# SBUF re-layout of the graph-attention kernel: fewer weight slots, shared places for x, adjacency chunks and layernorm scratch, double-buffered transpose blocks, mask reloads moved to the scalar queue

A Trainium2 kernel in raw Bass, reviewed for correctness before it was run.

## The reference

~~~python
import numpy as np
import jax
import jax.numpy as jnp
def _softmax(x, axis=-1):
    return jax.nn.softmax(x, axis=axis)
def _gelu(x):
    return jax.nn.gelu(x, approximate=True)
def _silu(x):
    return jax.nn.silu(x)
def _sigmoid(x):
    return jax.nn.sigmoid(x)
def _layernorm(x, axis=-1, eps=1e-05):
    m = jnp.mean(x, axis=axis, keepdims=True)
    v = jnp.var(x, axis=axis, keepdims=True)
    return (x - m) / jnp.sqrt(v + eps)
def _scatter_add(tgt, idx, src, axis=0):
    return tgt.at[idx].add(src)
def _segment_sum(src, seg, n):
    return jax.ops.segment_sum(src, seg, n)
kernel_name = 'mk_adj_resnorm_d1_adj_r2_cd0312'
def setup_inputs(seed: int=0):
    np.random.seed(seed)
    _w = jnp.asarray
    def _rec_inputs():
        import jax
        import jax.numpy as jnp
        _gk = jax.random.key(seed)
        x = -0.000929 + 1 * jax.random.normal(jax.random.fold_in(_gk, 1), (2048, 256), jnp.float32)
        _a = jax.random.bernoulli(jax.random.fold_in(_gk, 2), 0.00390625, (2048, 2048))
        _af = _a.astype(jnp.float32)
        _af = _af * jax.random.uniform(jax.random.fold_in(_gk, 3), (2048, 2048), jnp.float32, 0.05, 5.22011)
        adj = _af
        return (x, adj)
    x, adj = _rec_inputs()
    def _L0_gnn_setup():
        import jax, jax.numpy as jnp
        import numpy as np
        N = 1024
        HID = 256
        H = 8
        key = jax.random.key(seed)
        ks = jax.random.split(key, 8)
        x = jax.random.normal(ks[0], (N, HID), dtype=jnp.float32)
        sp = jax.random.normal(ks[1], (N, N), dtype=jnp.float32)
        zero_mask = jax.random.uniform(ks[2], (N, N)) < 0.2
        spatial_encoding = jnp.where(zero_mask, 0.0, sp)
        edge_encoding = jax.random.normal(ks[3], (N, N), dtype=jnp.float32)
        s = 1.0 / np.sqrt(HID)
        Wq = jax.random.normal(ks[4], (HID, HID * H), dtype=jnp.float32) * s
        Wk = jax.random.normal(ks[5], (HID, HID * H), dtype=jnp.float32) * s
        Wv = jax.random.normal(ks[6], (HID, HID * H), dtype=jnp.float32) * s
        Wout = jax.random.normal(ks[7], (HID * H, HID), dtype=jnp.float32) * (1.0 / np.sqrt(HID * H))
        return {'x': x, 'spatial_encoding': spatial_encoding, 'edge_encoding': edge_encoding, 'Wq': Wq, 'Wk': Wk, 'Wv': Wv, 'Wout': Wout}
    _L0_gnn_all = _L0_gnn_setup()
    _L0_gnn_in = {k: v for k, v in _L0_gnn_all.items() if k in ('Wq', 'Wk', 'Wv', 'Wout')}
    del _L0_gnn_all
    return {'x': x, 'adj': adj, 'L0_gnn_Wq': _L0_gnn_in['Wq'], 'L0_gnn_Wk': _L0_gnn_in['Wk'], 'L0_gnn_Wv': _L0_gnn_in['Wv'], 'L0_gnn_Wout': _L0_gnn_in['Wout']}
def reference(x, adj, L0_gnn_Wq, L0_gnn_Wk, L0_gnn_Wv, L0_gnn_Wout):
    import jax
    import jax.numpy as jnp
    def _L0_gnn_ref(x, spatial_encoding, edge_encoding, Wq, Wk, Wv, Wout):
        import jax, jax.numpy as jnp
        import numpy as np
        N = 1024
        HID = 256
        H = 8
        n, d = x.shape
        h = Wq.shape[1] // d
        scale = d ** (-0.5)
        q = (x @ Wq).reshape(h, n, d)
        k = (x @ Wk).reshape(h, n, d)
        v = (x @ Wv).reshape(h, n, d)
        a = jnp.einsum('hnd,hmd->hnm', q, k) * scale
        a = a + spatial_encoding + edge_encoding
        mask = spatial_encoding == 0.0
        a = jnp.where(mask, -1000000.0, a)
        a = jax.nn.softmax(a, axis=-1)
        a = jnp.where(mask, 0.0, a)
        out = jnp.einsum('hnm,hmd->hnd', a, v)
        out = out.transpose(1, 0, 2).reshape(n, h * d)
        return out @ Wout
    x = _layernorm(x + _L0_gnn_ref(x, adj, adj, L0_gnn_Wq, L0_gnn_Wk, L0_gnn_Wv, L0_gnn_Wout), axis=-1)
    return x
_drawn_inputs = setup_inputs
def setup_inputs(seed=0):
    import zlib
    import numpy as np
    out = dict(_drawn_inputs(seed))
    spreads = {}
    factors = {}
    for name, (base, spread) in spreads.items():
        noise = np.random.default_rng([zlib.crc32(name.encode()), seed]).standard_normal(out[name].shape)
        drawn = base * np.exp(spread * noise) if base else spread * noise
        out[name] = jnp.asarray(drawn.astype(out[name].dtype))
    for name, factor in factors.items():
        out[name] = (out[name] * factor).astype(out[name].dtype)
    return out
~~~

## The kernel before

This version passed the check below.

~~~python
from contextlib import ExitStack
import concourse.bass as bass
from concourse import mybir
F32 = mybir.dt.float32
F32R = mybir.dt.float32r
U8 = mybir.dt.uint8
ALU = mybir.AluOpType
ACT = mybir.ActivationFunctionType
AX_X = mybir.AxisListType.X
P = 128
BANK = 512
HI, LO = 0, 1
BIG = 2.0 ** 100
FLOOR = -1.0e6
NO_FLOOR = -(2.0 ** 120)
LOWEST = -3.0e38
EPS = 1e-5
QUAD, QUADS = 32, 4
LAG = 3
RING = 6
SLOTS = 6
def graph_attention_layernorm(nc, x, adj, wq, wk, wv, wout, out):
    N, D = x.shape
    H = wq.shape[1] // D
    C = N // (N // H)
    R = N // H
    KC = D // P
    HALVES = R // P
    TILES = C * HALVES
    BANKS = N // BANK
    TPB = BANK // P
    CHUNKS = N // P
    ALL = H * TILES
    SCALE = float(D) ** -0.5
    assert C == H and KC == 2 and HALVES == 2 and BANKS == 4 and BANK == KC * R and TILES == 16
    with ExitStack() as ctx:
        def sem(name):
            return ctx.enter_context(nc.semaphore(name))
        def sbuf(name, shape, dt=F32, where=ctx):
            return where.enter_context(nc.sbuf_tensor(name, shape, dt))
        m_dram = nc.dram_tensor("m_dram", [TILES, P, N], F32, kind="Internal").ap()
        y_acc = sbuf("y_acc", [P, TILES, D])
        ident = sbuf("ident", [P, P])
        k_split = sbuf("k_split", [P, 2, KC, N], F32R)
        v_split = sbuf("v_split", [P, CHUNKS, 2, D], F32R)
        q_split = [sbuf(f"q_split{i}", [P, 2, KC, R], F32R) for i in range(2)]
        vt_split = [sbuf(f"vt_split{i}", [P, 2, KC, R], F32R) for i in range(2)]
        before = ExitStack()
        raw_places = []
        for i in range(SLOTS + 1):
            sbuf(f"high_place{i}", [P, KC, D], where=before)
            raw_places.append(sbuf(f"raw_w{i}", [P, KC, D], where=before))
        raw_slot, raw_wout = raw_places[:SLOTS], raw_places[SLOTS]
        before.close()
        w_slot = [sbuf(f"w_slot{i}", [P, 2, KC, D], F32R) for i in range(SLOTS)]
        w_out = sbuf("w_out", [P, 2, KC, D], F32R)
        x_t = sbuf("x_t", [P, 2, KC, R], F32R)
        raw_x = sbuf("raw_x", [P, HALVES, D])
        m_sb = [sbuf(f"m_sb{i}", [P, N]) for i in range(2)]
        t_p = sbuf("t_p", [P, N])
        blocks = sbuf("blocks", [P, N])
        p_turned = sbuf("p_turned", [P, N])
        p_split = [sbuf(f"p_split{i}", [P, 2, N], F32R) for i in range(2)]
        adj_chunk = [sbuf(f"adj_chunk{i}", [P, BANK]) for i in range(2)]
        zero_mark = sbuf("zero_mark", [P, BANK], U8)
        small = sbuf("small", [P, 180])
        taken = [0]
        def part_of_small(n):
            taken[0] += n
            return small[:, taken[0] - n:taken[0]]
        maxima = part_of_small(TILES * (BANKS + 1)).rearrange("p (t b) -> p t b", t=TILES)
        neg_max, row_sum, floor_exp, rdenom, count, no_mask = (part_of_small(TILES) for _ in range(6))
        chunk_count = part_of_small(BANKS)
        ln = adj_chunk[0]
        bn = ln[:, 0:6]
        mean_var = ln[:, 8:8 + 2 * TILES].rearrange("p (t s) -> p t s", s=2)
        var_eps, std, rstd, newton, inv = (ln[:, 64 + i * TILES:64 + (i + 1) * TILES] for i in range(5))
        y_bank = [ctx.enter_context(nc.psum_tensor(f"y_bank{i}", [P, BANK], F32)) for i in range(2)]
        bank = [ctx.enter_context(nc.psum_tensor(f"bank{i}", [P, BANK], F32)) for i in range(RING)]
        ident_filled, ident_ready = sem("ident_filled"), sem("ident_ready")
        x_loaded = sem("x_loaded")
        w_loaded = [sem(f"w_loaded{i}") for i in range(SLOTS)]
        w_hi, w_lo = sem("w_hi"), sem("w_lo")
        wout_loaded, wout_hi, wout_lo = sem("wout_loaded"), sem("wout_hi"), sem("wout_lo")
        y_init = sem("y_init")
        projected, proj_hi = sem("projected"), sem("proj_hi")
        scores_done = sem("scores_done")
        emptied = [sem(f"emptied{i}") for i in range(RING)]
        max_ready, exp_done, floor_done = sem("max_ready"), sem("exp_done"), sem("floor_done")
        turned = sem("turned")
        shuffled = [sem(f"shuffled{i}") for i in range(QUADS)]
        p_hi, p_lo = sem("p_hi"), sem("p_lo")
        denom_ready, rdenom_ready = sem("denom_ready"), sem("rdenom_ready")
        y_done, y_half, y_added = sem("y_done"), sem("y_half"), sem("y_added")
        adj_loaded = [sem(f"adj_loaded{i}") for i in range(2)]
        marked, m_chunk, counted, floor_part, floors = (sem("marked"), sem("m_chunk"), sem("counted"),
                                                        sem("floor_part"), sem("floors"))
        m_stored = sem("m_stored")
        m_loaded = [sem(f"m_loaded{i}") for i in range(2)]
        bn_ready, mv_ready, ln_var, ln_std = sem("bn_ready"), sem("mv_ready"), sem("ln_var"), sem("ln_std")
        ln_step, normed, stored = sem("ln_step"), sem("normed"), sem("stored")
        adj_rows = adj.rearrange("(f p c) j -> c f p j", f=HALVES, c=C)
        x_tokens = x.rearrange("(f p c) e -> f p c e", f=HALVES, c=C)
        out_tokens = out.rearrange("(f p c) e -> f p c e", f=HALVES, c=C)
        y_tokens = y_acc[:].rearrange("p (c f) e -> p f c e", f=HALVES)
        TERMS = [(a, b, k) for k in range(KC) for a, b in ((HI, HI), (HI, LO), (LO, HI))]
        home, nth, fills = {}, {}, [0] * RING
        def give_home(key):
            r = len(home) % RING
            fills[r] += 1
            home[key] = (r, fills[r])
            if key[0] != "s":
                nth[key] = len(nth)
        w_order = {}
        def in_order(key):
            give_home(key)
            if key[0] in ("k", "q", "vt"):
                w_order[key] = len(w_order)
        VALUES_FROM = LAG
        LAST_Q = 2 * (C - 2)
        TURN_X = LAST_Q + 1
        in_order(("x", 0))
        for tau in range(ALL):
            h, t = divmod(tau, TILES)
            if t == 0:
                for c in range(C):
                    in_order(("k", h, c))
                in_order(("q", h, 0))
            if t == VALUES_FROM:
                for c in range(C + 1):
                    if c < C:
                        in_order(("vt", h, c))
                    if c:
                        in_order(("v", h, c - 1))
            for b in range(BANKS):
                in_order(("s", tau, b))
                if b == 1 and t % 2 == 0 and t <= LAST_Q:
                    in_order(("q", h, t // 2 + 1))
                if b == 1 and t == TURN_X and h + 1 < H:
                    in_order(("x", h + 1))
        w_keys = list(w_order)
        def q_slot(h, c):
            return q_split[(h * C + c) % 2]
        def halves(bank_ap):
            return bank_ap[:].rearrange("p (o r) -> p o r", o=2)
        def place_of(key, part):
            kind, h = key[0], key[1]
            if kind == "x":
                return x_t[:, part]
            if kind == "k":
                return k_split[:, part, :, key[2] * R:(key[2] + 1) * R]
            if kind == "q":
                return q_slot(h, key[2])[:, part]
            if kind == "vt":
                return vt_split[key[2] % 2][:, part]
            return v_split[:, key[2] * HALVES:(key[2] + 1) * HALVES, part, :]
        def w_of(key):
            return w_slot[w_order[key] % SLOTS]
        def rows_of(w, h):
            return w[h * R:(h + 1) * R, :].rearrange("(a p) e -> p a e", p=P)
        def quad(i):
            return slice(i * QUAD, (i + 1) * QUAD)
        def by_chunk(ap):
            return ap.rearrange("p (j i b) -> p j i b", i=QUADS, b=QUAD)
        with nc.Block() as block:
            @block.sync
            def _(sp):
                src = {"k": wk, "q": wq, "vt": wv}
                def load_x(h):
                    if h:
                        sp.wait_ge(projected, nth["x", h - 1] + 1)
                    sp.dma_start(raw_x[:], rows_of(x, h)).then_inc(x_loaded, 16)
                loaded = [0]
                def load_w(upto):
                    while loaded[0] < min(upto, len(w_keys)):
                        n = loaded[0]
                        loaded[0] = n + 1
                        key = w_keys[n]
                        if n >= SLOTS:
                            sp.wait_ge(projected, nth[w_keys[n - SLOTS]] + 1)
                        columns = src[key[0]].rearrange("(k p) n -> p k n", p=P)[:, :, key[2] * D:(key[2] + 1) * D]
                        sp.dma_start(raw_slot[n % SLOTS][:], columns).then_inc(w_loaded[n % SLOTS], 16)
                def load_w_behind(*key):
                    load_w(w_order[key] + SLOTS + 1)
                def load_wout(h):
                    if h:
                        sp.wait_ge(projected, nth["v", h - 1, C - 1] + 1)
                    sp.dma_start(raw_wout[:], rows_of(wout, h)).then_inc(wout_loaded, 16)
                def load_adj(a):
                    if a >= TILES * BANKS:
                        return
                    t, q = divmod(a, BANKS)
                    if a >= 2:
                        sp.wait_ge(m_chunk, a - 1)
                    sp.dma_start(adj_chunk[a % 2][:], adj_rows[t // 2, t % 2][:, q * BANK:(q + 1) * BANK]
                                 ).then_inc(adj_loaded[a % 2], 16)
                def store_m(t):
                    sp.wait_ge(m_chunk, (t + 1) * BANKS)
                    if t:
                        sp.wait_ge(m_stored, 16 * t)
                    sp.dma_start(m_dram[t], m_sb[t % 2][:]).then_inc(m_stored, 16)
                def load_m(tau):
                    sp.wait_ge(max_ready, tau - 1)
                    if tau == TILES:
                        sp.wait_ge(m_stored, 16 * TILES)
                    sp.dma_start(m_sb[tau % 2][:], m_dram[tau % TILES]).then_inc(m_loaded[tau % 2], 16)
                def shuffle(tau, i):
                    if i == 0:
                        sp.wait_ge(turned, tau + 1)
                    if tau:
                        sp.wait_ge(p_lo, 4 * (tau - 1) + i + 1)
                    for j in range(QUADS):
                        sp.dma_start(p_turned[quad(j), i * BANK:(i + 1) * BANK],
                                     blocks[quad(i), j * BANK:(j + 1) * BANK]).then_inc(shuffled[i], 16)
                load_x(0)
                load_w(2)
                load_adj(0)
                load_w(3)
                load_adj(1)
                load_w(SLOTS)
                for a in range(2, BANKS):
                    load_w_behind("k", 0, a - 2)
                    load_adj(a)
                for c in range(2, 6):
                    load_w_behind("k", 0, c)
                load_wout(0)
                for tau in range(ALL + 1):
                    h, t = divmod(tau, TILES)
                    if h == 0:
                        store_m(t)
                        if t == 1:
                            for f in range(HALVES):
                                sp.dma_start(y_tokens[:, f], x_tokens[f]).then_inc(y_init, 16)
                    if TILES <= tau + 1 < ALL:
                        load_m(tau + 1)
                    opens, sums = tau < ALL and t == 0, t == VALUES_FROM
                    if opens:
                        if h:
                            load_wout(h)
                        load_w_behind("k", h, 2)
                    if sums:
                        load_w_behind("vt", h, 1)
                    for i in range(QUADS):
                        if tau:
                            shuffle(tau - 1, i)
                        if h == 0 and t + 1 < TILES:
                            load_adj((t + 1) * BANKS + i)
                        if opens:
                            load_w_behind("k", h, 3 + i)
                        if sums:
                            load_w_behind("vt", h, 2 + i)
                    if opens:
                        load_w_behind("q", h, 0)
                    if sums:
                        load_w_behind("vt", h, C - 1)
                    if tau < ALL and t % 2 == 0 and t <= LAST_Q:
                        load_w_behind("q", h, t // 2 + 1)
                    if t == 1 and h + 1 < H:
                        load_x(h + 1)
                assert loaded[0] == len(w_keys)
                def store_out(first, stop):
                    for f in range(HALVES):
                        sp.dma_start(out_tokens[f][:, first:stop], y_tokens[:, f, first:stop]).then_inc(stored, 16)
                sp.wait_ge(normed, 8)
                store_out(0, 4)
                sp.wait_ge(normed, TILES - 2)
                store_out(4, C - 1)
                for f in range(HALVES):
                    sp.wait_ge(normed, TILES - 1 + f)
                    sp.dma_start(out_tokens[f][:, C - 1], y_tokens[:, f, C - 1]).then_inc(stored, 16)
                sp.wait_ge(stored, 16 * 3 * HALVES)
            @block.tensor
            def _(pe):
                def own(key):
                    r, fill = home[key]
                    if fill > 1:
                        pe.wait_ge(emptied[r], fill - 1)
                    return bank[r]
                def wait_emptied(key):
                    r, fill = home[key]
                    pe.wait_ge(emptied[r], fill)
                def project(key, left, right):
                    dst = own(key)
                    for o in range(2):
                        for i, (a, b, k) in enumerate(TERMS):
                            mm = nc.tensor.matmul(dst[:, o * R:(o + 1) * R], left[:, a, k, o * P:(o + 1) * P],
                                                  right[:, b, k, :], start=(i == 0), stop=(i == len(TERMS) - 1))
                    mm.then_inc(projected, 1)
                def project_x(key):
                    pe.wait_ge(w_lo, w_order[key] + 1)
                    project(key, w_of(key), x_t)
                def turn_x(h):
                    dst = own(("x", h))
                    pe.wait_ge(x_loaded, 16 * (h + 1))
                    for kc in range(KC):
                        for f in range(HALVES):
                            mm = nc.tensor.transpose(dst[:, kc * R + f * P:kc * R + (f + 1) * P],
                                                     raw_x[:, f, kc * P:(kc + 1) * P], ident[:])
                    mm.then_inc(projected, 1)
                def scores(tau, b):
                    h, t = divmod(tau, TILES)
                    f = t % 2
                    dst = own(("s", tau, b))
                    q = q_slot(h, t // 2)
                    if b == 0 and f == 0:
                        wait_emptied(("q", h, t // 2))
                    if t == 0:
                        wait_emptied(("k", h, 2 * b))
                        wait_emptied(("k", h, 2 * b + 1))
                    for i, (a, kk, k) in enumerate(TERMS):
                        mm = nc.tensor.matmul(dst[:], q[:, a, k, f * P:(f + 1) * P],
                                              k_split[:, kk, k, b * BANK:(b + 1) * BANK],
                                              start=(i == 0), stop=(i == len(TERMS) - 1))
                    mm.then_inc(scores_done, 1)
                def values(tau, g):
                    h, t = divmod(tau, TILES)
                    y = y_bank[tau % 2]
                    if g == 0:
                        pe.wait_ge(p_lo, 4 * (tau + 1))
                        if tau >= 2:
                            pe.wait_ge(y_added, tau - 1)
                    if t == 0:
                        wait_emptied(("v", h, 2 * g))
                        wait_emptied(("v", h, 2 * g + 1))
                    for j in range(TPB * g, TPB * (g + 1)):
                        hi, lo = (p_split[tau % 2][:, part, j * P:(j + 1) * P] for part in (HI, LO))
                        first, last = j == 0, j == CHUNKS - 1
                        if first:
                            nc.tensor.matmul(y[:], hi, v_split[:, j].rearrange("p s d -> p (s d)"),
                                             start=True, stop=False)
                        nc.tensor.matmul(y[:, 0:D], lo, v_split[:, j, HI], start=False, stop=False)
                        if not first:
                            mm = nc.tensor.matmul(y[:], hi, v_split[:, j].rearrange("p s d -> p (s d)"),
                                                  start=False, stop=last)
                    if g == BANKS - 1:
                        mm.then_inc(y_done, 1)
                pe.wait_ge(ident_ready, 1)
                turn_x(0)
                wait_emptied(("x", 0))
                for tau in range(ALL + LAG):
                    h, t = divmod(tau, TILES)
                    if tau < ALL and t == 0:
                        if h:
                            wait_emptied(("x", h))
                        for c in range(C):
                            project_x(("k", h, c))
                        project_x(("q", h, 0))
                    if tau < ALL and t == VALUES_FROM:
                        pe.wait_ge(wout_lo, h + 1)
                        for c in range(C + 1):
                            if c < C:
                                project_x(("vt", h, c))
                            if c:
                                wait_emptied(("vt", h, c - 1))
                                project(("v", h, c - 1), vt_split[(c - 1) % 2], w_out)
                    for g in range(BANKS):
                        if tau < ALL:
                            scores(tau, g)
                            if g == 1 and t % 2 == 0 and t <= LAST_Q:
                                project_x(("q", h, t // 2 + 1))
                            if g == 1 and t == TURN_X and h + 1 < H:
                                turn_x(h + 1)
                        if tau >= LAG:
                            values(tau - LAG, g)
            @block.gpsimd
            def _(pool):
                nc.gpsimd.memset(t_p[:, 0:P], 1.0).then_inc(ident_filled, 1)
                pool.wait_ge(ident_filled, 1)
                nc.gpsimd.affine_select(out=ident[:], in_=t_p[:, 0:P], compare_op=ALU.is_equal, fill=0.0, base=0,
                                        pattern=[[-1, P]], channel_multiplier=1).then_inc(ident_ready, 1)
                split = [0]
                def lo_w(upto):
                    while split[0] < min(upto, len(w_keys)):
                        n = split[0]
                        split[0] = n + 1
                        w = w_slot[n % SLOTS]
                        pool.wait_ge(w_hi, n + 1)
                        nc.gpsimd.tensor_tensor(w[:, LO], raw_slot[n % SLOTS][:], w[:, HI].bitcast(F32),
                                                ALU.subtract).then_inc(w_lo, 1)
                def lo_wout(h):
                    pool.wait_ge(wout_hi, h + 1)
                    nc.gpsimd.tensor_tensor(w_out[:, LO], raw_wout[:], w_out[:, HI].bitcast(F32),
                                            ALU.subtract).then_inc(wout_lo, 1)
                def lo_p(tau, i):
                    hi, lo = (by_chunk(p_split[tau % 2][:, part])[:, :, i, :] for part in (HI, LO))
                    pool.wait_ge(p_hi, 4 * tau + i + 1)
                    nc.gpsimd.tensor_tensor(lo, p_turned[:, i * BANK:(i + 1) * BANK].rearrange(
                        "p (j b) -> p j b", b=QUAD), hi.bitcast(F32), ALU.subtract).then_inc(p_lo, 1)
                lo_w(3)
                for tau in range(ALL + LAG):
                    h, t = divmod(tau, TILES)
                    if tau < ALL and t == 0:
                        for c in range(C):
                            lo_w(w_order["k", h, c] + 4)
                            if c % 2 == 1 and tau:
                                lo_p(tau - 2, c // 2)
                        lo_w(w_order["q", h, 0] + 4)
                        lo_wout(h)
                    if tau < ALL and t == VALUES_FROM:
                        for c in range(C):
                            lo_w(w_order["vt", h, c] + 4)
                            if c % 2 == 1:
                                lo_p(tau - 2, c // 2)
                    for i in range(QUADS):
                        if 2 <= tau < ALL + 2 and not (tau < ALL and t in (0, VALUES_FROM)):
                            lo_p(tau - 2, i)
                    if tau < ALL and t % 2 == 0 and t <= LAST_Q:
                        lo_w(w_order["q", h, t // 2 + 1] + 5)
            @block.scalar
            def _(act):
                split = [0]
                def hi_w(upto):
                    while split[0] < min(upto, len(w_keys)):
                        n = split[0]
                        split[0] = n + 1
                        w = w_slot[n % SLOTS]
                        act.wait_ge(w_loaded[n % SLOTS], 16 * (n // SLOTS + 1))
                        nc.scalar.activation(w[:, HI], raw_slot[n % SLOTS][:], ACT.Copy).then_inc(w_hi, 1)
                def hi_wout(h):
                    act.wait_ge(wout_loaded, 16 * (h + 1))
                    nc.scalar.activation(w_out[:, HI], raw_wout[:], ACT.Copy).then_inc(wout_hi, 1)
                def hi_of(key):
                    act.wait_ge(projected, nth[key] + 1)
                    nc.scalar.activation(place_of(key, HI), halves(bank[home[key][0]]), ACT.Copy,
                                         scale=SCALE / 2 if key[0] == "q" else 1.0).then_inc(proj_hi, 1)
                def exp_tile(tau):
                    t = tau % TILES
                    act.wait_ge(max_ready, tau + 1)
                    nc.scalar.activation(t_p[:], t_p[:], ACT.Exp, bias=neg_max[:, t:t + 1], scale=1.0,
                                         accum_out=row_sum[:, t:t + 1]).then_inc(exp_done, 1)
                    nc.scalar.activation(floor_exp[:, t:t + 1], maxima[:, t, BANKS:BANKS + 1], ACT.Exp,
                                         bias=neg_max[:, t:t + 1], scale=1.0).then_inc(floor_done, 1)
                def hi_p(tau, i):
                    if i == 0 and tau >= 2:
                        act.wait_ge(y_done, tau - 1)
                    act.wait_ge(shuffled[i], 64 * (tau + 1))
                    nc.scalar.activation(by_chunk(p_split[tau % 2][:, HI])[:, :, i, :],
                                         p_turned[:, i * BANK:(i + 1) * BANK].rearrange("p (j b) -> p j b", b=QUAD),
                                         ACT.Copy).then_inc(p_hi, 1)
                def sqrt_of(part, tiles):
                    act.wait_ge(ln_var, part + 1)
                    nc.scalar.activation(std[:, tiles], var_eps[:, tiles], ACT.Sqrt).then_inc(ln_std, 1)
                hi_of(("x", 0))
                hi_w(3)
                for tau in range(ALL + LAG):
                    h, t = divmod(tau, TILES)
                    if 1 <= tau <= ALL:
                        exp_tile(tau - 1)
                    if tau < ALL and t == 0:
                        for c in range(C):
                            hi_of(("k", h, c))
                            hi_w(w_order["k", h, c] + 4)
                            if c % 2 == 1 and tau:
                                hi_p(tau - 2, c // 2)
                        hi_of(("q", h, 0))
                        hi_w(w_order["q", h, 0] + 4)
                        hi_wout(h)
                    if tau < ALL and t == VALUES_FROM:
                        for c in range(C + 1):
                            if c < C:
                                hi_of(("vt", h, c))
                                hi_w(w_order["vt", h, c] + 4)
                            if c:
                                hi_of(("v", h, c - 1))
                            if c % 2 == 1:
                                hi_p(tau - 2, c // 2)
                    for i in range(QUADS):
                        if 2 <= tau < ALL + 2 and not (tau < ALL and t in (0, VALUES_FROM)):
                            hi_p(tau - 2, i)
                    if tau < ALL and t % 2 == 0 and t <= LAST_Q:
                        hi_of(("q", h, t // 2 + 1))
                        hi_w(w_order["q", h, t // 2 + 1] + 5)
                    if t == TURN_X and h + 1 < H:
                        hi_of(("x", h + 1))
                sqrt_of(0, slice(0, TILES - 1))
                sqrt_of(1, slice(TILES - 1, TILES))
            @block.vector
            def _(dve):
                def lo_of(key):
                    r = home[key][0]
                    dve.wait_ge(proj_hi, nth[key] + 1)
                    hi = place_of(key, HI).bitcast(F32)
                    if key[0] == "q":
                        nc.vector.scalar_tensor_tensor(out=place_of(key, LO), in0=halves(bank[r]), scalar=SCALE / 2,
                                                       in1=hi, op0=ALU.mult, op1=ALU.subtract
                                                       ).then_inc(emptied[r], 1)
                    else:
                        nc.vector.tensor_tensor(place_of(key, LO), halves(bank[r]), hi, ALU.subtract
                                                ).then_inc(emptied[r], 1)
                def score(tau, b):
                    r, t = home["s", tau, b][0], tau % TILES
                    dve.wait_ge(scores_done, BANKS * tau + b + 1)
                    if b == 0 and tau >= TILES:
                        dve.wait_ge(m_loaded[tau % 2], 16 * (tau // 2 - TILES // 2 + 1))
                    if b == 0 and tau:
                        dve.wait_ge(turned, tau)
                    if tau < TILES:
                        dve.wait_ge(m_chunk, (tau + 1) * BANKS)
                    nc.vector.tensor_tensor_reduce(out=t_p[:, b * BANK:(b + 1) * BANK], in0=bank[r][:],
                                                   in1=m_sb[tau % 2][:, b * BANK:(b + 1) * BANK], scale=2.0,
                                                   scalar=LOWEST, op0=ALU.add, op1=ALU.max,
                                                   accum_out=maxima[:, t, b:b + 1]).then_inc(emptied[r], 1)
                def row_max(tau):
                    t = tau % TILES
                    for b in range(BANKS):
                        r, fill = home["s", tau, b]
                        dve.wait_ge(emptied[r], fill)
                    if tau < TILES:
                        dve.wait_ge(floors, tau + 1)
                    nc.vector.tensor_reduce(neg_max[:, t:t + 1], maxima[:, t], AX_X, ALU.max,
                                            negate=True).then_inc(max_ready, 1)
                def turn(tau):
                    if tau:
                        for i in range(QUADS):
                            dve.wait_ge(shuffled[i], 64 * tau)
                    dve.wait_ge(exp_done, tau + 1)
                    nc.vector.transpose(blocks[:].rearrange("p (q j b) -> p j q b", q=QUADS, b=QUAD),
                                        t_p[:].rearrange("p (j q b) -> p j q b", q=QUADS, b=QUAD)
                                        ).then_inc(turned, 1)
                def denominator(tau):
                    t = tau % TILES
                    dve.wait_ge(floor_done, tau + 1)
                    nc.vector.scalar_tensor_tensor(out=row_sum[:, t:t + 1], in0=floor_exp[:, t:t + 1],
                                                   scalar=count[:, t:t + 1], in1=row_sum[:, t:t + 1],
                                                   op0=ALU.mult, op1=ALU.add).then_inc(denom_ready, 1)
                    dve.wait_ge(denom_ready, tau + 1)
                    nc.vector.reciprocal(rdenom[:, t:t + 1], row_sum[:, t:t + 1]).then_inc(rdenom_ready, 1)
                def add_y(tau):
                    t = tau % TILES
                    y = y_acc[:, t, :]
                    if tau == 0:
                        dve.wait_ge(y_init, 32)
                    dve.wait_ge(rdenom_ready, tau + 1)
                    dve.wait_ge(y_done, tau + 1)
                    nc.vector.scalar_tensor_tensor(out=y, in0=y_bank[tau % 2][:, 0:D], scalar=rdenom[:, t:t + 1], in1=y,
                                                   op0=ALU.mult, op1=ALU.add).then_inc(y_half, 1)
                    dve.wait_ge(y_half, tau + 1)
                    nc.vector.scalar_tensor_tensor(out=y, in0=y_bank[tau % 2][:, D:2 * D], scalar=rdenom[:, t:t + 1],
                                                   in1=y, op0=ALU.mult, op1=ALU.add).then_inc(y_added, 1)
                def build(t, q):
                    a = t * BANKS + q
                    rows = BANK // C
                    dve.wait_ge(adj_loaded[a % 2], 16 * (a // 2 + 1))
                    if a:
                        dve.wait_ge(m_chunk, a)
                    nc.vector.tensor_scalar(zero_mark[:], adj_chunk[a % 2][:], 0.0, None, ALU.is_equal, ALU.add,
                                            accum_out=chunk_count[:, q:q + 1]).then_inc(marked, 1)
                    if q == 0 and t >= 2:
                        dve.wait_ge(m_stored, 16 * (t - 1))
                    dve.wait_ge(marked, a + 1)
                    nc.vector.scalar_tensor_tensor(
                        out=m_sb[t % 2][:].rearrange("p (c r) -> p c r", c=C)[:, :, q * rows:(q + 1) * rows],
                        in0=zero_mark[:].rearrange("p (r c) -> p c r", c=C), scalar=-BIG,
                        in1=adj_chunk[a % 2][:].rearrange("p (r c) -> p c r", c=C),
                        op0=ALU.mult, op1=ALU.add).then_inc(m_chunk, 1)
                    if q == BANKS - 1:
                        nc.vector.tensor_reduce(count[:, t:t + 1], chunk_count, AX_X, ALU.add).then_inc(counted, 1)
                        dve.wait_ge(counted, t + 1)
                        nc.vector.tensor_scalar(no_mask[:, t:t + 1], count[:, t:t + 1], 0.0, NO_FLOOR,
                                                ALU.is_equal, ALU.mult).then_inc(floor_part, 1)
                        dve.wait_ge(floor_part, t + 1)
                        nc.vector.tensor_scalar(maxima[:, t, BANKS:BANKS + 1], no_mask[:, t:t + 1], FLOOR, None,
                                                ALU.add).then_inc(floors, 1)
                def moments(t):
                    dve.wait_ge(y_added, (H - 1) * TILES + t + 1)
                    if t:
                        dve.wait_ge(mv_ready, t)
                    nc.vector.bn_stats(bn, y_acc[:, t, :]).then_inc(bn_ready, 1)
                    dve.wait_ge(bn_ready, t + 1)
                    nc.vector.bn_aggr(mean_var[:, t, :], bn).then_inc(mv_ready, 1)
                def all_vars(part, tiles):
                    dve.wait_ge(mv_ready, tiles.stop)
                    nc.vector.tensor_scalar(var_eps[:, tiles], mean_var[:, tiles, 1], EPS, None,
                                            ALU.add).then_inc(ln_var, 1)
                def inverse_std(part, tiles):
                    dve.wait_ge(ln_std, part + 1)
                    nc.vector.reciprocal(rstd[:, tiles], std[:, tiles]).then_inc(ln_step, 1)
                    dve.wait_ge(ln_step, 5 * part + 1)
                    nc.vector.tensor_tensor(newton[:, tiles], rstd[:, tiles], rstd[:, tiles],
                                            ALU.mult).then_inc(ln_step, 1)
                    dve.wait_ge(ln_step, 5 * part + 2)
                    nc.vector.tensor_tensor(inv[:, tiles], newton[:, tiles], var_eps[:, tiles],
                                            ALU.mult).then_inc(ln_step, 1)
                    dve.wait_ge(ln_step, 5 * part + 3)
                    nc.vector.tensor_scalar(newton[:, tiles], inv[:, tiles], -0.5, 1.5, ALU.mult,
                                            ALU.add).then_inc(ln_step, 1)
                    dve.wait_ge(ln_step, 5 * part + 4)
                    nc.vector.tensor_tensor(inv[:, tiles], newton[:, tiles], rstd[:, tiles],
                                            ALU.mult).then_inc(ln_step, 1)
                    dve.wait_ge(ln_step, 5 * part + 5)
                def normalise(first, stop):
                    for t in range(first, stop):
                        nc.vector.tensor_scalar(y_acc[:, t, :], y_acc[:, t, :], mean_var[:, t, 0:1], inv[:, t:t + 1],
                                                ALU.subtract, ALU.mult).then_inc(normed, 1)
                lo_of(("x", 0))
                for tau in range(ALL + LAG + 1):
                    h, t = divmod(tau, TILES)
                    if tau > LAG:
                        add_y(tau - LAG - 1)
                        if tau - LAG - 1 >= (H - 1) * TILES:
                            moments((tau - LAG - 1) % TILES)
                    if tau < ALL and t == 0:
                        lo_of(("k", h, 0))
                        if tau:
                            lo_of(("k", h, 1))
                            turn(tau - 1)
                        else:
                            build(0, 0)
                            lo_of(("k", h, 1))
                        for c in range(2, C):
                            lo_of(("k", h, c))
                            if tau == 0 and c % 2 == 0:
                                build(0, c // 2)
                        lo_of(("q", h, 0))
                    elif tau < ALL and t == VALUES_FROM:
                        lo_of(("vt", h, 0))
                        turn(tau - 1)
                        for c in range(1, C + 1):
                            if c < C:
                                lo_of(("vt", h, c))
                            lo_of(("v", h, c - 1))
                            if tau < TILES and c % 2 == 0:
                                build(t + 1, c // 2 - 1)
                    elif 1 <= tau <= ALL:
                        turn(tau - 1)
                    for b in range(BANKS):
                        if tau < ALL:
                            score(tau, b)
                            if b == 0 and tau:
                                denominator(tau - 1)
                            if b == 2 and t % 2 == 0 and t <= LAST_Q:
                                lo_of(("q", h, t // 2 + 1))
                            if b == 2 and t == TURN_X and h + 1 < H:
                                lo_of(("x", h + 1))
                            if b == BANKS - 1:
                                row_max(tau)
                            if tau + 1 < TILES and t != VALUES_FROM:
                                build(t + 1, b)
                    if tau == ALL:
                        denominator(tau - 1)
                all_vars(0, slice(0, TILES - 1))
                all_vars(1, slice(TILES - 1, TILES))
                inverse_std(0, slice(0, TILES - 1))
                normalise(0, TILES - 1)
                inverse_std(1, slice(TILES - 1, TILES))
                normalise(TILES - 1, TILES)
_INS = ["x", "adj", "L0_gnn_Wq", "L0_gnn_Wk", "L0_gnn_Wv", "L0_gnn_Wout"]
def kernel(**inputs):
    import numpy as _np
    import concourse.bacc as _bacc
    from concourse.bass_utils import run_bass_kernel_spmd as _run
    nc = _bacc.Bacc("TRN2", target_bir_lowering=False, num_devices=1)
    arrays, args = {}, []
    for name in _INS:
        a = _np.ascontiguousarray(inputs[name])
        arrays[f"in_{name}_dram"] = a
        args.append(nc.dram_tensor(f"in_{name}_dram", a.shape, mybir.dt.from_np(a.dtype), kind="ExternalInput").ap())
    args.append(nc.dram_tensor("out_0_dram", inputs["x"].shape, F32, kind="ExternalOutput").ap())
    graph_attention_layernorm(nc, *args)
    r = _run(nc, [arrays], core_ids=[0])
    return r.results[0]["out_0_dram"]
~~~

## The change

The change frees SBUF so that the 32x32-transposed probabilities can be double-buffered in `blocks`, which lets a tile's transpose run while the previous tile's shuffle DMAs are still reading. The space comes from cutting the weight ring to five slots, placing `raw_x` in the low half of `x_t`, keeping adjacency chunks in the late tiles of `y_acc`, and putting layernorm scratch in `m_sb[0]`. Mask reloads move from the sync queue to the scalar queue, where the preceding `exp_tile` already orders them. The waits for x, late y and the shuffles are adjusted to match.

~~~diff
--- before.py
+++ after.py
@@ -17,9 +17,9 @@
 EPS = 1e-5
 QUAD, QUADS = 32, 4
 LAG = 3
 RING = 6
-SLOTS = 6
+SLOTS = 5
 def graph_attention_layernorm(nc, x, adj, wq, wk, wv, wout, out):
     N, D = x.shape
     H = wq.shape[1] // D
     C = N // (N // H)
@@ -49,20 +49,22 @@
         raw_places = []
         for i in range(SLOTS + 1):
             sbuf(f"high_place{i}", [P, KC, D], where=before)
             raw_places.append(sbuf(f"raw_w{i}", [P, KC, D], where=before))
+        sbuf("high_place_x", [P, HALVES, D], where=before)
+        raw_x = sbuf("raw_x", [P, HALVES, D], where=before)
         raw_slot, raw_wout = raw_places[:SLOTS], raw_places[SLOTS]
         before.close()
         w_slot = [sbuf(f"w_slot{i}", [P, 2, KC, D], F32R) for i in range(SLOTS)]
         w_out = sbuf("w_out", [P, 2, KC, D], F32R)
         x_t = sbuf("x_t", [P, 2, KC, R], F32R)
-        raw_x = sbuf("raw_x", [P, HALVES, D])
         m_sb = [sbuf(f"m_sb{i}", [P, N]) for i in range(2)]
         t_p = sbuf("t_p", [P, N])
-        blocks = sbuf("blocks", [P, N])
+        blocks = [sbuf(f"blocks{i}", [P, N]) for i in range(2)]
         p_turned = sbuf("p_turned", [P, N])
         p_split = [sbuf(f"p_split{i}", [P, 2, N], F32R) for i in range(2)]
-        adj_chunk = [sbuf(f"adj_chunk{i}", [P, BANK]) for i in range(2)]
+        Y_LATE = TILES - 4
+        adj_chunk = [y_acc[:, Y_LATE + 2 * i:Y_LATE + 2 * i + 2, :].rearrange("p a d -> p (a d)") for i in range(2)]
         zero_mark = sbuf("zero_mark", [P, BANK], U8)
         small = sbuf("small", [P, 180])
         taken = [0]
         def part_of_small(n):
@@ -70,9 +72,9 @@
             return small[:, taken[0] - n:taken[0]]
         maxima = part_of_small(TILES * (BANKS + 1)).rearrange("p (t b) -> p t b", t=TILES)
         neg_max, row_sum, floor_exp, rdenom, count, no_mask = (part_of_small(TILES) for _ in range(6))
         chunk_count = part_of_small(BANKS)
-        ln = adj_chunk[0]
+        ln = m_sb[0]
         bn = ln[:, 0:6]
         mean_var = ln[:, 8:8 + 2 * TILES].rearrange("p (t s) -> p t s", s=2)
         var_eps, std, rstd, newton, inv = (ln[:, 64 + i * TILES:64 + (i + 1) * TILES] for i in range(5))
         y_bank = [ctx.enter_context(nc.psum_tensor(f"y_bank{i}", [P, BANK], F32)) for i in range(2)]
@@ -81,9 +83,9 @@
         x_loaded = sem("x_loaded")
         w_loaded = [sem(f"w_loaded{i}") for i in range(SLOTS)]
         w_hi, w_lo = sem("w_hi"), sem("w_lo")
         wout_loaded, wout_hi, wout_lo = sem("wout_loaded"), sem("wout_hi"), sem("wout_lo")
-        y_init = sem("y_init")
+        y_init, y_late = sem("y_init"), sem("y_late")
         projected, proj_hi = sem("projected"), sem("proj_hi")
         scores_done = sem("scores_done")
         emptied = [sem(f"emptied{i}") for i in range(RING)]
         max_ready, exp_done, floor_done = sem("max_ready"), sem("exp_done"), sem("floor_done")
@@ -167,9 +169,9 @@
             def _(sp):
                 src = {"k": wk, "q": wq, "vt": wv}
                 def load_x(h):
                     if h:
-                        sp.wait_ge(projected, nth["x", h - 1] + 1)
+                        sp.wait_ge(projected, nth["q", h - 1, C - 1] + 1)
                     sp.dma_start(raw_x[:], rows_of(x, h)).then_inc(x_loaded, 16)
                 loaded = [0]
                 def load_w(upto):
                     while loaded[0] < min(upto, len(w_keys)):
@@ -191,28 +193,23 @@
                         return
                     t, q = divmod(a, BANKS)
                     if a >= 2:
                         sp.wait_ge(m_chunk, a - 1)
-                    sp.dma_start(adj_chunk[a % 2][:], adj_rows[t // 2, t % 2][:, q * BANK:(q + 1) * BANK]
+                    sp.dma_start(adj_chunk[a % 2], adj_rows[t // 2, t % 2][:, q * BANK:(q + 1) * BANK]
                                  ).then_inc(adj_loaded[a % 2], 16)
                 def store_m(t):
                     sp.wait_ge(m_chunk, (t + 1) * BANKS)
                     if t:
                         sp.wait_ge(m_stored, 16 * t)
                     sp.dma_start(m_dram[t], m_sb[t % 2][:]).then_inc(m_stored, 16)
-                def load_m(tau):
-                    sp.wait_ge(max_ready, tau - 1)
-                    if tau == TILES:
-                        sp.wait_ge(m_stored, 16 * TILES)
-                    sp.dma_start(m_sb[tau % 2][:], m_dram[tau % TILES]).then_inc(m_loaded[tau % 2], 16)
                 def shuffle(tau, i):
                     if i == 0:
                         sp.wait_ge(turned, tau + 1)
                     if tau:
                         sp.wait_ge(p_lo, 4 * (tau - 1) + i + 1)
                     for j in range(QUADS):
                         sp.dma_start(p_turned[quad(j), i * BANK:(i + 1) * BANK],
-                                     blocks[quad(i), j * BANK:(j + 1) * BANK]).then_inc(shuffled[i], 16)
+                                     blocks[tau % 2][quad(i), j * BANK:(j + 1) * BANK]).then_inc(shuffled[i], 16)
                 load_x(0)
                 load_w(2)
                 load_adj(0)
                 load_w(3)
@@ -229,11 +226,14 @@
                     if h == 0:
                         store_m(t)
                         if t == 1:
                             for f in range(HALVES):
-                                sp.dma_start(y_tokens[:, f], x_tokens[f]).then_inc(y_init, 16)
-                    if TILES <= tau + 1 < ALL:
-                        load_m(tau + 1)
+                                sp.dma_start(y_tokens[:, f, :Y_LATE // 2], x_tokens[f][:, :Y_LATE // 2]
+                                             ).then_inc(y_init, 16)
+                        if t == TILES - 1:
+                            for f in range(HALVES):
+                                sp.dma_start(y_tokens[:, f, Y_LATE // 2:], x_tokens[f][:, Y_LATE // 2:]
+                                             ).then_inc(y_late, 16)
                     opens, sums = tau < ALL and t == 0, t == VALUES_FROM
                     if opens:
                         if h:
                             load_wout(h)
@@ -254,9 +254,9 @@
                     if sums:
                         load_w_behind("vt", h, C - 1)
                     if tau < ALL and t % 2 == 0 and t <= LAST_Q:
                         load_w_behind("q", h, t // 2 + 1)
-                    if t == 1 and h + 1 < H:
+                    if t == LAST_Q and h + 1 < H:
                         load_x(h + 1)
                 assert loaded[0] == len(w_keys)
                 def store_out(first, stop):
                     for f in range(HALVES):
@@ -439,14 +439,20 @@
                                          ACT.Copy).then_inc(p_hi, 1)
                 def sqrt_of(part, tiles):
                     act.wait_ge(ln_var, part + 1)
                     nc.scalar.activation(std[:, tiles], var_eps[:, tiles], ACT.Sqrt).then_inc(ln_std, 1)
+                def load_m(tau):
+                    if tau == TILES:
+                        act.wait_ge(m_stored, 16 * TILES)
+                    act.dma_start(m_sb[tau % 2][:], m_dram[tau % TILES]).then_inc(m_loaded[tau % 2], 16)
                 hi_of(("x", 0))
                 hi_w(3)
                 for tau in range(ALL + LAG):
                     h, t = divmod(tau, TILES)
                     if 1 <= tau <= ALL:
                         exp_tile(tau - 1)
+                    if TILES <= tau + 1 < ALL:
+                        load_m(tau + 1)
                     if tau < ALL and t == 0:
                         for c in range(C):
                             hi_of(("k", h, c))
                             hi_w(w_order["k", h, c] + 4)
@@ -509,13 +515,13 @@
                         dve.wait_ge(floors, tau + 1)
                     nc.vector.tensor_reduce(neg_max[:, t:t + 1], maxima[:, t], AX_X, ALU.max,
                                             negate=True).then_inc(max_ready, 1)
                 def turn(tau):
-                    if tau:
+                    if tau >= 2:
                         for i in range(QUADS):
-                            dve.wait_ge(shuffled[i], 64 * tau)
+                            dve.wait_ge(shuffled[i], 64 * (tau - 1))
                     dve.wait_ge(exp_done, tau + 1)
-                    nc.vector.transpose(blocks[:].rearrange("p (q j b) -> p j q b", q=QUADS, b=QUAD),
+                    nc.vector.transpose(blocks[tau % 2][:].rearrange("p (q j b) -> p j q b", q=QUADS, b=QUAD),
                                         t_p[:].rearrange("p (j q b) -> p j q b", q=QUADS, b=QUAD)
                                         ).then_inc(turned, 1)
                 def denominator(tau):
                     t = tau % TILES
@@ -529,8 +535,10 @@
                     t = tau % TILES
                     y = y_acc[:, t, :]
                     if tau == 0:
                         dve.wait_ge(y_init, 32)
+                    if tau == Y_LATE:
+                        dve.wait_ge(y_late, 32)
                     dve.wait_ge(rdenom_ready, tau + 1)
                     dve.wait_ge(y_done, tau + 1)
                     nc.vector.scalar_tensor_tensor(out=y, in0=y_bank[tau % 2][:, 0:D], scalar=rdenom[:, t:t + 1], in1=y,
                                                    op0=ALU.mult, op1=ALU.add).then_inc(y_half, 1)
@@ -542,17 +550,17 @@
                     rows = BANK // C
                     dve.wait_ge(adj_loaded[a % 2], 16 * (a // 2 + 1))
                     if a:
                         dve.wait_ge(m_chunk, a)
-                    nc.vector.tensor_scalar(zero_mark[:], adj_chunk[a % 2][:], 0.0, None, ALU.is_equal, ALU.add,
+                    nc.vector.tensor_scalar(zero_mark[:], adj_chunk[a % 2], 0.0, None, ALU.is_equal, ALU.add,
                                             accum_out=chunk_count[:, q:q + 1]).then_inc(marked, 1)
                     if q == 0 and t >= 2:
                         dve.wait_ge(m_stored, 16 * (t - 1))
                     dve.wait_ge(marked, a + 1)
                     nc.vector.scalar_tensor_tensor(
                         out=m_sb[t % 2][:].rearrange("p (c r) -> p c r", c=C)[:, :, q * rows:(q + 1) * rows],
                         in0=zero_mark[:].rearrange("p (r c) -> p c r", c=C), scalar=-BIG,
-                        in1=adj_chunk[a % 2][:].rearrange("p (r c) -> p c r", c=C),
+                        in1=adj_chunk[a % 2].rearrange("p (r c) -> p c r", c=C),
                         op0=ALU.mult, op1=ALU.add).then_inc(m_chunk, 1)
                     if q == BANKS - 1:
                         nc.vector.tensor_reduce(count[:, t:t + 1], chunk_count, AX_X, ALU.add).then_inc(counted, 1)
                         dve.wait_ge(counted, t + 1)
~~~

## The check

The check is the build for the chip, then a run in the instruction-level simulator with its race detector on. The run must end, and the outputs must be finite and agree with the reference within bounds. The ways it can end:

A. it passes
B. a data race: two accesses to the same memory (SBUF, PSUM or DRAM) that nothing orders, a PSUM bank conflict among them
C. a semaphore race: a wait that different increments can meet, or an increment or clear that is not ordered with a wait and can change what the wait sees
D. deadlock or hang: instructions wait on each other for ever, whether the build finds the cycle, the simulator stops, or the run times out
E. NaN or inf turns up in an output or on the way
F. wrong values: finite, but they differ from the reference by more than the check allows
G. a read of memory that was never written or still holds another tile's data, or an access out of bounds
H. the build refuses the kernel: no space, an operand or instruction that the hardware rules do not allow, or a check of the builder such as low-precision accumulation
I. the chip stops the program with an error

## The review, before the run

**Space and aliases.** The tensors sum to 210,640 bytes per partition, against 212,688 before, so they fit. Six raw pairs plus the x pair are 7 x 4096 bytes, matched by five `w_slot`, `w_out` and `x_t`. `raw_x` therefore lies exactly on `x_t[:, LO]`.

**raw_x.** `lo_of(("x", h))` writes after `projected` and then `proj_hi`, so after the transposes have read `raw_x`. `load_x` now waits for `nth["q", h - 1, C - 1] + 1`, the last projection that reads the old `x_t`. Safe.

**blocks.** `turn(tau)` waits for `64 * (tau - 1)`, which is the completion of shuffle tau-2 on the same buffer. Shuffle tau-1 cannot supply those counts early, because its `p_lo` wait already implies that shuffle tau-2 landed. Safe.

**adj_chunk and y_late.** Chunks use tiles 12..15, and the early `y_init` loads cover tiles 0..11. The late load follows `store_m(15)`, which waits for all 64 `m_chunk` counts. `add_y(12)` waits for `y_late` 32. Safe.

**load_m on ACT.** It follows `exp_tile(tau - 1)`, whose `max_ready` wait covers the last score that read that buffer. Safe.

**SLOTS = 5 against fixed lookaheads.** `load_w_behind(key)` now loads through n = w_order + 5, where it used to reach w_order + 6. The consumers still ask for `w_order + 4` or `+ 5` exclusive. Head 0 numbers k as 0..7, q0..q2 as 8..10, vt0..vt7 as 11..18, and q3 onward from 19.

- tau = 0: ACT wants n = 11 after q0. SP issues it after `load_adj(7)`, which needs `m_chunk` 6. That needs only `score(0, 1)` and the builds, so it is late but not cyclic.
- tau = 3, the value projections: SP runs `shuffle(2, i)`, `load_adj(16 + i)`, `load_w_behind("vt", 0, 2 + i)`. These reach n = 18, 19, 20, 21 for i = 0..3. Weight 21 is thus issued only after `shuffle(2, 3)`.
- `shuffle(2, 3)` waits for `p_lo` >= 4*1 + 3 + 1 = 8, which is `lo_p(1, 3)`.
- Pool reaches `lo_p(1, 3)` at c = 7, after `lo_w(18 + 4)`, which includes n = 21. It also needs `p_hi` 8.
- ACT at c = 7 runs `hi_w(22)`, again including n = 21, before `hi_p(tau - 2, 3)`. It waits for `w_loaded[1]` >= 80. Only n = 1, 6, 11 and 16 have been issued, giving 64.

The cycle closes: SP waits for Pool's `p_lo`, Pool waits for ACT, and ACT waits for SP's load. No earlier call loads n = 21: the calls for q0, q1, q2 and vt1 end at 13, 14, 15 and 17. With six slots, n = 21 was issued at i = 2, behind `shuffle(2, 2)`, which needs only `lo_p(1, 2)` at c = 5.

The k opening survives. It uses `3 + i`, so for h >= 1 its last needed weight is issued at i = 2.

**ln in m_sb[0].** This is a second fault, far later. `moments(0)` runs at tau = 116 and writes columns 0..5 and 8..9 of `m_sb[0]`. `score(116, 0)` reads that buffer afterwards in the same trip, and `load_m` for 116 to 126 keeps rewriting it. At `moments(0)` no wait orders the DVE write against the DMA of `load_m(116)`. It would be a race and corrupt both scores and moments, but the run stops at tau = 3.

**Numerics and unwritten reads.** The arithmetic is unchanged. Every aliased region is written before it is read on the trips up to the stall.

The least trusted place is the SP order at `t == VALUES_FROM`: the load behind vt5 sits after `shuffle(tau - 1, 3)`.

A 1%, B 5%, C 1%, D 90%, E 0.5%, F 1%, G 0.5%, H 1%, I 0%.

Forecast: D

## The result

The version deadlocked.

~~~text
DeadlockException: Deadlock detected!
simulate(): machine quiescent with 26 timeline(s) still parked — deadlock:
  core 0 I-15168: parked on SemWait { wait: SyncWait { sync_type: semaphore, id: 108, ant_name: Some("w_hi"), wait_mode: sem_ge_imm, wait_value: Some(22), wait_reg: None }, receive_overhead_ns: 35 }
  core 0 I-15170: parked on DeviceAcquire { device: Engine { engine: Pool, component: WAIT_STAGE }, role: OTHER, parts: DeviceParts { mask: 65535, mode: 0 } }
  core 0 I-15172: parked on DeviceAcquire { device: Engine { engine: Pool, component: WAIT_STAGE }, role: OTHER, parts: DeviceParts { mask: 65535, mode: 0 } }
  core 0 I-15174: parked on DeviceAcquire { device: Engine { engine: Pool, component: WAIT_STAGE }, role: OTHER, parts: DeviceParts { mask: 65535, mode: 0 } }
  core 0 I-15176: parked on DeviceAcquire { device: Engine { engine: Pool, component: WAIT_STAGE }, role: OTHER, parts: DeviceParts { mask: 65535, mode: 0 } }
  core 0 I-15178: parked on DeviceAcquire { device: Engine { engine: Pool, component: WAIT_STAGE }, role: OTHER, parts: DeviceParts { mask: 65535, mode: 0 } }
  core 0 I-15180: parked on DeviceAcquire { device: Engine { engine: Pool, component: WAIT_STAGE }, role: OTHER, parts: DeviceParts { mask: 65535, mode: 0 } }
  core 0 I-15182: parked on DeviceAcquire { device: Engine { engine: Pool, component: WAIT_STAGE }, role: OTHER, parts: DeviceParts { mask: 65535, mode: 0 } }
  core 0 I-15184: parked on DeviceAcquire { device: Engine { engine: Pool, component: WAIT_STAGE }, role: OTHER, parts: DeviceParts { mask: 65535, mode: 0 } }
  core 0 I-15192: parked on DeviceAcquire { device: Engine { engine: Pool, component: ISSUE_QUEUE }, role: OTHER, parts: DeviceParts { mask: 65535, mode: 0 } }
  core 0 I-16655: parked on SemWait { wait: SyncWait { sync_type: semaphore, id: 104, ant_name: Some("w_loaded1"), wait_mode: sem_ge_imm, wait_value: Some(80), wait_reg: None }, receive_overhead_ns: 8 }
  core 0 I-16657: parked on DeviceAcquire { device: Engine { engine: Activation, component: WAIT_STAGE }, role: OTHER, parts: DeviceParts { mask: 65535, mode: 0 } }
  core 0 I-16659: parked on DeviceAcquire { device: Engine { engine: Activation, component: WAIT_STAGE }, role: OTHER, parts: DeviceParts { mask: 65535, mode: 0 } }
  core 0 I-16661: parked on DeviceAcquire { device: Engine { engine: Activation, component: WAIT_STAGE }, role: OTHER, parts: DeviceParts { mask: 65535, mode: 0 } }
  core 0 I-16663: parked on DeviceAcquire { device: Engine { engine: Activation, 
~~~

## The repair

A later version passed the same check. Against the failing version:

~~~diff
--- before.py
+++ after.py
@@ -73,7 +73,7 @@
         maxima = part_of_small(TILES * (BANKS + 1)).rearrange("p (t b) -> p t b", t=TILES)
         neg_max, row_sum, floor_exp, rdenom, count, no_mask = (part_of_small(TILES) for _ in range(6))
         chunk_count = part_of_small(BANKS)
-        ln = m_sb[0]
+        ln = sbuf("ln", [P, 144])
         bn = ln[:, 0:6]
         mean_var = ln[:, 8:8 + 2 * TILES].rearrange("p (t s) -> p t s", s=2)
         var_eps, std, rstd, newton, inv = (ln[:, 64 + i * TILES:64 + (i + 1) * TILES] for i in range(5))
@@ -241,14 +241,14 @@
                     if sums:
                         load_w_behind("vt", h, 1)
                     for i in range(QUADS):
+                        if opens:
+                            load_w_behind("k", h, 3 + i)
+                        if sums:
+                            load_w_behind("vt", h, 2 + i)
                         if tau:
                             shuffle(tau - 1, i)
                         if h == 0 and t + 1 < TILES:
                             load_adj((t + 1) * BANKS + i)
-                        if opens:
-                            load_w_behind("k", h, 3 + i)
-                        if sums:
-                            load_w_behind("vt", h, 2 + i)
                     if opens:
                         load_w_behind("q", h, 0)
                     if sums:
~~~

## Which parts matter

Each of these was run through the same check:

- only the part of the repair at lines 76 to 76 (from `ln = m_sb[0]`) of the failing version: deadlocked, as before
- only the part of the repair at lines 244 to 244 (from `if tau:`) of the failing version: failed with a data race ("RaceCondition: Single-core race (core 0) / WRITE(m_sb0) without proper synchronization with prior op WRITE(m_sb0) that updates m_loaded0 to 816, but this WRITE only waited on m_loaded0 >= 800. The prior op is SDMA packets on HWDGE queue of Activation (qActDynamicHW) engines 0,1,2,3,4,5,6,7,8,9,10,11,12,13,14,15 (#100 on engine 0). / Prior Instruction I-18864 : ACT DMACopy out=[dt.float32@m_sb0_set:[[2048, 128], [1, 2048]]] in=[dt.float32@m_dram_set+1048576:[[2048, 128], [1, 2048]]] queue=qActDynamicHW mode=Copy oob_is_err=True cce_op=AluOpType.bypass sin")
- only the part of the repair at lines 248 to 251 (from `if opens:`) of the failing version: deadlocked, as before
- the repair without its part at lines 76 to 76 (from `ln = m_sb[0]`) of the failing version: failed with a data race ("RaceCondition: Single-core race (core 0) / WRITE(m_sb0) without proper synchronization with prior op WRITE(m_sb0) that updates m_loaded0 to 816, but this WRITE only waited on m_loaded0 >= 800. The prior op is SDMA packets on HWDGE queue of Activation (qActDynamicHW) engines 0,1,2,3,4,5,6,7,8,9,10,11,12,13,14,15 (#100 on engine 0). / Prior Instruction I-18864 : ACT DMACopy out=[dt.float32@m_sb0_set:[[2048, 128], [1, 2048]]] in=[dt.float32@m_dram_set+1048576:[[2048, 128], [1, 2048]]] queue=qActDynamicHW mode=Copy oob_is_err=True cce_op=AluOpType.bypass sin")
- the repair without its part at lines 244 to 244 (from `if tau:`) of the failing version: deadlocked, as before
- the repair without its part at lines 248 to 251 (from `if opens:`) of the failing version: passed the check

## Why

**The fault.** `SLOTS` went from 6 to 5. `load_w_behind` calls `load_w(w_order[key] + SLOTS + 1)`, so the bound of each such call on the sync queue is now one weight lower. ACT and Pool keep their lookahead at the value projections: `hi_w(w_order["vt", h, c] + 4)` and `lo_w(w_order["vt", h, c] + 4)`.

In head 0, `w_order` gives 0..7 to k, 8..10 to q0..q2, 11..18 to vt0..vt7 and 19 onward to q3 onward. The stop is in trip tau = 3, with these three places in code order:

- **SP**, i = 3: `shuffle(2, 3)`, then `load_adj(19)`, then `load_w_behind("vt", h, 2 + i)`. That last call ends at 16 + 6 = 22, so it is the first to issue n = 21. The calls at i = 0, 1, 2 end with n = 18, 19 and 20.
- **Pool**, c = 7: `lo_w(22)`, then `lo_p(1, 3)`.
- **ACT**, c = 7: `hi_w(22)`, and only later `hi_p(1, 3)`.

`shuffle(2, 3)` waits for `p_lo` >= 4 * 1 + 3 + 1 = 8, which only `lo_p(1, 3)` supplies. Pool stands in front of it at `w_hi` >= 22. ACT, which must raise `w_hi`, stands at weight 21: slot 21 % 5 = 1, value 16 * (21 // 5 + 1) = 80. SP holds that load behind the shuffle. The tool prints both waits, `w_hi` with 22 and `w_loaded1` with 80. Its list breaks off before any SP entry, so SP's place comes from the code.

With six slots, n = 21 was issued at i = 2, behind `shuffle(2, 2)`. That shuffle needs only `lo_p(1, 2)`, at c = 5.

**What cures it.** The lines inserted before `if tau:` (line 244) put the weight loads ahead of `shuffle`. At i = 3, the load of weight 21 then stands behind the shuffles of i = 0 to 2 but no longer behind `shuffle(2, 3)`, and its own wait is the projection of vt5 (n - 5 = 16). This is a real cure of the order. With that part alone the program no longer deadlocks and fails later with a race; without it, it deadlocks.

**The second fault.** `ln = m_sb[0]` is independent and was hidden by the stop. `moments(0)` runs on DVE in trip tau = 116, before `score(116, 0)`. The race names a load that raises `m_loaded0` to 816. 816 / 16 = 51 gives tau // 2 = 58, so it is `load_m(116)`; its source offset 1048576 = 4 * 128 * 2048 is tile 4 = 116 % 16. DVE had waited only for 800, at `score(114, 0)`. The racing write is not named in the shown text; the values point to `moments(0)`.

The overlap would also let `bn` overwrite mask columns that `score(116, 0)` reads, and later loads overwrite `mean_var`. The new `ln` tensor of 144 columns (64 + 5 * 16) separates the uses, so it cures this fault rather than silencing the check. Alone it leaves the deadlock.

**What does not matter.** Deleting the old calls (lines 248 to 251) is tidying. After the hoist they load nothing, and the repair passes without the deletion.

**Not settled.** Hoisting only the `sums` call, shortening the lookahead on ACT and Pool, and going back to six slots were not run. By the count the `opens` call did not need to move: for h >= 1 the last weight needed before `lo_p(tau - 2, 3)` is issued at i = 2.

## On a chip

The deadlock would also stop a chip: by the code, the three in-order streams wait on semaphores that only each other's later instructions raise. The Trainium skill's page on debugging hangs lists unsatisfiable semaphore waits as a cause of kernel hangs. Once that is cured, the overlap in `m_sb[0]` could corrupt mask values and moments on a chip, by the code; no chip run is shown.

## The review in hindsight

The review was right in letter and cause. The deciding step was to number the weights and set each engine's lookahead against SP's issue order: "Weight 21 is thus issued only after `shuffle(2, 3)`." It then found that `p_lo` 8 comes from `lo_p(1, 3)`, behind `lo_w(18 + 4)`.

Its wait of `w_loaded[1]` >= 80 and the `lo_w` bound of 22 match the tool's two printed semaphore waits exactly. It also separated the k opening from the value projections, which the code bears out.

It named the second fault with the right trip: "At `moments(0)` no wait orders the DVE write against the DMA of `load_m(116)`." The run with only the hoist fails in that way, at `m_loaded0` 816. It ranked this second because the program stops at tau = 3 first, and the runs confirm that order. No real flaw shows in the argument for D.

## What to carry to other kernels

When a ring gets fewer slots, recount every constant lookahead on every queue against the producer's issue order, trip by trip. A load placed behind a wait in one in-order queue must not be needed, directly or through another engine, before the instruction that satisfies that wait. When scratch moves onto another buffer, list every DMA and every engine instruction that still reads or writes it during the new use; a deadlock can hide such a race until it is cured.
